# A change to a kernel

A Trainium2 kernel in Tile for eight cores. Each change is traced through the code before it is run; then its result is given, and at the end why.

## The inputs

From the reference program:

~~~python
kernel_name = 'mk_recurrent_d2_jaxref_r8_f7e1cc'
~~~

The reference program's inputs, by name, type and shape, before any split over the cores:

~~~text
L0_attn_x: bfloat16 [4, 256, 256]
L0_attn_Wq: bfloat16 [256, 256]
L0_attn_Wk: bfloat16 [256, 256]
L0_attn_Wv: bfloat16 [256, 256]
L0_attn_Wo: bfloat16 [256, 256]
L0_ffn_router_weight: bfloat16 [16, 256]
L0_ffn_router_bias: bfloat16 [16]
L0_ffn_gate_up_proj: bfloat16 [16, 256, 512]
L0_ffn_gate_up_proj_bias: bfloat16 [16, 512]
L0_ffn_down_proj: bfloat16 [16, 256, 256]
L0_ffn_down_proj_bias: bfloat16 [16, 256]
L1_attn_Wqk: bfloat16 [256, 256]
L1_attn_bqk: bfloat16 [256]
L1_attn_Wv: bfloat16 [256, 256]
L1_attn_bv: bfloat16 [256]
L1_attn_Wu: bfloat16 [256, 256]
L1_attn_bu: bfloat16 [256]
L1_attn_Wo: bfloat16 [256, 256]
L1_attn_bo: bfloat16 [256]
L1_attn_ln_g: bfloat16 [256]
L1_attn_ln_b: bfloat16 [256]
L1_ffn_router_w: bfloat16 [256, 32]
L1_ffn_w_gate: bfloat16 [32, 256, 96]
L1_ffn_w_up: bfloat16 [32, 256, 96]
L1_ffn_w_down: bfloat16 [32, 96, 256]
L1_ffn_ws_gate: bfloat16 [256, 512]
L1_ffn_ws_up: bfloat16 [256, 512]
L1_ffn_ws_down: bfloat16 [512, 256]
~~~

## The kernel

This version passes the check below.

~~~python
import numpy as np
import ml_dtypes
from concourse import mybir
import concourse.bass as bass
AF = mybir.ActivationFunctionType
AL = mybir.AluOpType
AX = mybir.AxisListType
ET = mybir.EngineType
BF = mybir.dt.bfloat16
F16 = mybir.dt.float16
F32 = mybir.dt.float32
NEG = -1.0e30
SILU_CAP = 11.914 / (1.0 + np.exp(-11.914))
def input_shard_spec():
    return {
        "L0_attn_x": (("core_a", "core_b"), None, None),
        "L0_ffn_gate_up_proj": ("hbm", None, None),
        "L0_ffn_gate_up_proj_bias": ("hbm", None),
        "L0_ffn_down_proj": ("hbm", None, None),
    }
def _tables():
    bf = ml_dtypes.bfloat16
    ident = np.eye(128)
    blk = (np.arange(128)[:, None] // 16 == np.arange(128)[None, :] // 16)
    t16 = np.concatenate([ident, blk], 1).astype(np.float16)
    swap = np.zeros((128, 128))
    e = np.arange(128)
    swap[(e // 16) * 16 + (e % 16 + 8) % 16, e] = 1.0
    ip = np.concatenate([ident, swap], 1).astype(bf)
    i = np.arange(128) % 8
    sign = np.where((np.arange(128) % 16) // 8 == 0, -1.0, 1.0)
    inv = 1.0 / 10000.0 ** (i / 8.0)
    colm = (np.arange(128)[:, None] // 16 % 2 == np.arange(2)[None, :]).astype(np.float64)
    csf = np.zeros((128, 514), np.float32)
    key = np.arange(256)
    ang = inv[:, None] * key[None, :]
    csf[:, 0:256] = np.cos(ang)
    csf[:, 256:512] = np.sin(ang) * sign[:, None]
    csf[:, 512:514] = colm
    msk = np.zeros((2, 128, 4, 128))
    sele = np.zeros((2, 128, 2, 128), np.float16)
    for p in range(2):
        q = 2 * np.arange(64) + p
        m = np.where(key[None, 0:128] <= q[:, None], 0.0, NEG)
        for g in range(4):
            for half in range(2):
                msk[p, 32 * g:32 * g + 32, half] = m[32 * half:32 * half + 32]
                for r in range(32):
                    msk[p, 32 * g + r, 2 + half, [32 * half + r, 64 + 32 * half + r]] = 1.0
                sele[p, 32 * g + 8 * p + 4 * half + g, half, :] = 1.0
    selm = np.zeros((128, 4, 128))
    for g in range(4):
        for j in range(4):
            selm[32 * g + j, j, :] = -1.0
    return t16, ip, csf, msk.astype(bf), sele, selm.astype(bf)
def kernel(tc, ins, outs):
    nc = tc.nc
    V, S, G, T, SP = nc.vector, nc.scalar, nc.gpsimd, nc.tensor, nc.sync
    t16_n, ip_n, csf_n, msk_n, sele_n, selm_n = _tables()
    t16_d = nc.inline_tensor(t16_n, name="t16")
    ip_d = nc.inline_tensor(ip_n, name="ip")
    csf_d = nc.inline_tensor(csf_n, name="csf")
    msk_d = nc.inline_tensor(msk_n, name="msk")
    sele_d = nc.inline_tensor(sele_n, name="sele")
    selm_d = nc.inline_tensor(selm_n, name="selm")
    pid = nc.partition_id()
    par = pid % 2
    rap = (pid + 1) % 2
    pair = (pid // 2) * 2
    mate = pair + rap
    with (
        tc.sbuf_pool(name="sb", bufs=1) as sb,
        tc.sbuf_pool(name="wk", bufs=3) as wk,
        tc.psum_pool(name="ps", bufs=1) as pp,
    ):
        def ps(tag, bufs, dt):
            return pp.tile([128, 512 if dt == F32 else 1024], dt, tag=tag, bufs=bufs, name="p" + tag)
        def pM(dt=F32):
            return ps("M", 7, dt)
        def pZ(dt=F32):
            return ps("Z", 1, dt)
        def st(shape, dt, name):
            return sb.tile(shape, dt, name=name)
        oth_all = st([128, 8, 256], BF, "oth_all")
        kv_all = st([128, 8, 256], BF, "kv_all")
        fin = st([128, 8, 256], BF, "fin")
        xt = st([128, 2, 256], BF, "xt")
        SP.dma_start(out=xt[:], in_=ins["L0_attn_x"][0].rearrange("(s p) d -> p s d", p=128))
        ip = st([128, 256], BF, "ip")
        S.dma_start(out=ip[:], in_=ip_d[:, :])
        idb = ip[:, 0:128]
        def wsq(name, eng=SP):
            t = st([128, 2, 256], BF, "w_" + name)
            eng.dma_start(out=t[:], in_=ins[name][:, :].rearrange("(c p) d -> p c d", p=128))
            return t
        wk_ = wsq("L0_attn_Wk")
        t16 = st([128, 256], F16, "t16")
        S.dma_start(out=t16[:], in_=t16_d[:, :])
        id16 = t16[:, 0:128]
        blk = t16[:, 128:256]
        wq_ = wsq("L0_attn_Wq")
        wr = st([16, 256], BF, "wr")
        S.dma_start(out=wr[:], in_=ins["L0_ffn_router_weight"][:, :])
        gub = st([8, 512], BF, "gub")
        S.dma_start(out=gub[:], in_=ins["L0_ffn_gate_up_proj_bias"][:, :])
        rb = st([128, 16], BF, "rb")
        V.memset(rb[:], 0.0)
        wgu = st([128, 8, 2, 512], BF, "wgu")
        wd = st([128, 8, 2, 256], BF, "wd")
        def ld_g(e):
            SP.dma_start(out=wgu[:, e], in_=ins["L0_ffn_gate_up_proj"][e].rearrange("(c p) f -> p c f", p=128))
        def ld_d(e):
            SP.dma_start(out=wd[:, e], in_=ins["L0_ffn_down_proj"][e].rearrange("(f p) h -> p f h", p=128))
        ld_g(0)
        SP.dma_start(out=rb[0:1, :], in_=ins["L0_ffn_router_bias"][:].unsqueeze(0))
        csf = st([128, 514], F32, "csf")
        SP.dma_start(out=csf[:], in_=csf_d[:, :])
        ld_g(1)
        ld_g(2)
        sele = st([128, 2, 128], F16, "sele")
        SP.dma_start(out=sele[:], in_=sele_d[bass.ds(par, 1), :, :, :].rearrange("a p e f -> p (a e) f"))
        ld_g(3)
        msk = st([128, 4, 128], BF, "msk")
        SP.dma_start(out=msk[:], in_=msk_d[bass.ds(par, 1), :, :, :].rearrange("a p e f -> p (a e) f"))
        ld_g(4)
        ld_g(5)
        wv_ = wsq("L0_attn_Wv")
        ld_d(0)
        ld_d(1)
        ld_g(6)
        ld_d(2)
        ld_d(3)
        ld_g(7)
        selm = st([128, 4, 128], BF, "selm")
        SP.dma_start(out=selm[:], in_=selm_d[:, :, :])
        for e in range(4, 8):
            ld_d(e)
        wo_ = wsq("L0_attn_Wo")
        db = st([16, 256], BF, "db")
        SP.dma_start(out=db[:], in_=ins["L0_ffn_down_proj_bias"][:, :])
        xo = st([128, 256], BF, "xo")
        SP.dma_start(out=xo[:], in_=ins["L0_attn_x"][0, bass.ds(par, 128, step=2), :])
        wqk1 = wsq("L1_attn_Wqk")
        wvu1 = st([128, 2, 512], BF, "wvu1")
        SP.dma_start(out=wvu1[:, :, 0:256], in_=ins["L1_attn_Wv"][:, :].rearrange("(c p) d -> p c d", p=128))
        SP.dma_start(out=wvu1[:, :, 256:512], in_=ins["L1_attn_Wu"][:, :].rearrange("(c p) d -> p c d", p=128))
        brow = st([128, 1024], BF, "brow")
        V.memset(brow[:], 0.0)
        for i, n in enumerate(["L1_attn_bqk", "L1_attn_bv", "L1_attn_bu", "L1_attn_bo"]):
            SP.dma_start(out=brow[0:1, 256 * i:256 * i + 256], in_=ins[n][:].unsqueeze(0))
        wr1 = st([128, 2, 32], BF, "wr1")
        SP.dma_start(out=wr1[:], in_=ins["L1_ffn_router_w"][:, :].rearrange("(c p) d -> p c d", p=128))
        wg1 = st([128, 16, 4, 96], BF, "wg1")
        wu1 = st([128, 16, 4, 96], BF, "wu1")
        wd1 = st([128, 24, 256], BF, "wd1")
        wgr = ins["L1_ffn_w_gate"][:, :, :].rearrange("(k u) (p c) i -> (u p) k (c i)", u=2, c=4)
        wur = ins["L1_ffn_w_up"][:, :, :].rearrange("(k u) (p c) i -> (u p) k (c i)", u=2, c=4)
        wdr = ins["L1_ffn_w_down"][:, :, :].rearrange("e i h -> (e i) h").rearrange("(f p) h -> p f h", p=128)
        wsg = st([128, 2, 512], BF, "wsg")
        wsu = st([128, 2, 512], BF, "wsu")
        lng = st([128, 256], BF, "lng")
        lnb = st([128, 256], BF, "lnb")
        def ld_gu(q):
            ks = slice(4 * q, 4 * q + 4)
            SP.dma_start(out=wg1[:, ks].rearrange("p k c i -> p k (c i)"), in_=wgr[:, ks])
            SP.dma_start(out=wu1[:, ks].rearrange("p k c i -> p k (c i)"), in_=wur[:, ks])
        def ld_dn(q):
            SP.dma_start(out=wd1[:, 6 * q:6 * q + 6], in_=wdr[:, 6 * q:6 * q + 6])
        ld_gu(0)
        SP.dma_start(out=wsg[:], in_=ins["L1_ffn_ws_gate"][:, :].rearrange("(c p) d -> p c d", p=128))
        SP.dma_start(out=wsu[:], in_=ins["L1_ffn_ws_up"][:, :].rearrange("(c p) d -> p c d", p=128))
        ld_gu(1)
        nhalf = st([128, 2], F32, "nhalf")
        G.memset(nhalf[:], -0.5)
        wrm = st([128, 512], BF, "wrm")
        G.memset(wrm[:], 0.0)
        onesb = st([128, 128], BF, "onesb")
        V.memset(onesb[:], 0.0)
        V.memset(onesb[0:1, :], 1.0)
        vv = st([128, 2, 256], F16, "vv")
        one16 = st([128, 32], F16, "one16")
        G.memset(one16[:], 1.0)
        with (
            tc.collective(replica_groups=[list(range(8))], shared_outs=[oth_all[:], kv_all[:], fin[:]], sems=6) as cc,
            tc.manual_schedule(engines={ET.PE, ET.Activation, ET.DVE, ET.SP}),
        ):
            sems = list(cc.sems)
            AG = dict(repeat="R p f -> S p R f")
            def xchg(i, out, in_):
                inc = cc.remote_dma_broadcast_einops(out, in_, remote_sem=sems[i], **AG)
                cc.wait_inc(sems[i], inc, acquire=[out])
            S.preload_act_table_set("silu_and_others")
            def warm(n, w=512):
                p_ = pM()
                for _ in range(n):
                    T.matmul(p_[:, 0:w], wrm[:, 0:128], wrm[:, 0:w], start=True, stop=True)
            warm(5)
            def ln_stats(src, n, name):
                stt_ = st([128, n, 6], F32, name + "s")
                mv = st([128, n, 2], F32, name + "mv")
                rs = st([128, n], F32, name + "rs")
                for t in range(n):
                    V.bn_stats(out=stt_[:, t], in_=src(t))
                for t in range(n):
                    V.bn_aggr(out=mv[:, t], in_=stt_[:, t])
                ve = st([128, n], F32, name + "ve")
                V.tensor_scalar(out=ve[:], in0=mv[:, :, 1], scalar1=1e-5, scalar2=None, op0=AL.add)
                G.tensor_tensor(out=rs[:], in0=ve[:], in1=nhalf[:, 0:n], op=AL.pow)
                return mv, rs
            mv, rs = ln_stats(lambda t: xt[:, t], 2, "ln0")
            xn = st([128, 2, 256], F16, "xn")
            for t in range(2):
                V.tensor_scalar(out=xn[:, t], in0=xt[:, t], scalar1=mv[:, t, 0:1], scalar2=rs[:, t:t + 1],
                                op0=AL.subtract, op1=AL.mult)
            def wT2(w, name):
                t = st([128, 2, 2, 2, 128], BF, name)
                ts = []
                for c in range(2):
                    p_ = pM()
                    for e in range(2):
                        T.matmul(p_[:, 256 * e:256 * e + 256], w[:, e, 128 * c:128 * c + 128], ip[:], start=True, stop=True)
                    ts.append(p_)
                def evac(c, on_act):
                    dst = t[:, c].rearrange("p a b k -> p (a b k)")
                    if on_act:
                        S.copy(dst, ts[c][:])
                    else:
                        V.tensor_copy(dst, ts[c][:])
                return t, evac
            wkT, ev_k = wT2(wk_, "wkT")
            pw = pM(BF)
            for c in range(2):
                T.transpose(pw[:, 16 * c:16 * c + 16], wr[:, 128 * c:128 * c + 128], idb[0:16, 0:16])
            ev_k(0, True)
            wrT = st([128, 2, 16], BF, "wrT")
            xT = st([128, 2, 256], F16, "xT")
            xnT = st([128, 2, 256], F16, "xnT")
            pxs = []
            for c in range(2):
                p_ = pM(F16)
                for t in range(2):
                    T.transpose(p_[:, 128 * t:128 * t + 128], xn[:, t, 128 * c:128 * c + 128], id16)
                pto = p_[:, 0:256].rearrange("p (i u) -> p i u", u=2)
                cp = S.copy if c else V.tensor_copy
                for o in range(2):
                    cp(xT[:, c, 128 * o:128 * o + 128].unsqueeze(2), pto[:, :, bass.ds(par if o == 0 else rap, 1)])
                pxs.append(p_)
            V.tensor_copy(wrT[:], pw[:, 0:32].rearrange("p (c e) -> p c e", c=2))
            for c in range(2):
                S.copy(xnT[:, c], pxs[c][:, 0:256])
            ev_k(1, True)
            wqT, ev_q = wT2(wq_, "wqT")
            def router_t(lg, n, nt, name):
                t8 = st([128, nt, 8], F32, name + "t8")
                for t in range(nt):
                    V.max(out=t8[:, t], in_=lg[:, t])
                nm = st([128, nt], F32, name + "nm")
                V.tensor_scalar(out=nm[:], in0=t8[:, :, 0], scalar1=-0.5, scalar2=None, op0=AL.mult)
                tnh = st([128, nt, n], F32, name + "th")
                for t in range(nt):
                    S.activation(out=tnh[:, t], in_=lg[:, t], func=AF.Tanh, scale=0.5, bias=nm[:, t:t + 1])
                return t8, tnh, st([128, nt, n], F32, name + "om")
            def router_e(tnh, om):
                V.tensor_scalar(out=om[:], in0=tnh[:], scalar1=-1.0, scalar2=1.0, op0=AL.mult, op1=AL.add)
                V.reciprocal(om[:], om[:])
                V.scalar_tensor_tensor(out=tnh[:], in0=tnh[:], scalar=1.0, in1=om[:], op0=AL.add, op1=AL.mult)
            def router_b(lg, t8, ex, n, nt, name, fac=None):
                me = st([128, nt, n], F32, name + "me")
                sm = st([128, nt], F32, name + "sm")
                for t in range(nt):
                    V.scalar_tensor_tensor(out=me[:, t], in0=lg[:, t], scalar=t8[:, t, 3:4], in1=ex[:, t], op0=AL.is_ge,
                                           op1=AL.mult, accum_out=sm[:, t:t + 1])
                rc = st([128, nt], F32, name + "rc")
                V.reciprocal(rc[:], sm[:])
                rep = 4 if n == 16 else 1
                o = st([128, nt, rep, 32], F16 if fac is None else F32, name + "o")
                if rep > 1:
                    G.memset(o[:], 0.0)
                for t in range(nt):
                    V.tensor_scalar(out=o[:, t, :, 0:n], in0=me[:, t].unsqueeze(1).broadcast_to([128, rep, n]),
                                    scalar1=rc[:, t:t + 1], scalar2=fac, op0=AL.mult, op1=AL.bypass if fac is None else AL.mult)
                return o
            lg = pM()
            lgv = lg[:, 0:32].rearrange("p (t e) -> p t e", t=2)
            for t in range(2):
                for c in range(2):
                    T.matmul(lgv[:, t], xT[:, c, 128 * t:128 * t + 128], wrT[:, c], start=(c == 0), stop=False)
                T.matmul(lgv[:, t], onesb[:], rb[:], start=False, stop=True)
            gubv = gub[:].rearrange("e (f k g) -> e f k g", f=2, g=2)
            for f in range(2):
                for g in range(2):
                    T.transpose(pw[:, 32 + 16 * f + 8 * g:40 + 16 * f + 8 * g], gubv[:, f, :, g], idb[0:8, 0:8])
            pgb = pw[:, 32:64].rearrange("p (f g e) -> p e f g", f=2, g=2)
            zz = pZ()
            hss = {}
            scb = st([128, 8, 256], F16, "scb")
            def moe_gu(e):
                pg, pu = pM(), pM()
                for dst, gu in ((pg, 0), (pu, 1)):
                    for f in range(2):
                        for c in range(2):
                            T.matmul(dst[:, 256 * f:256 * f + 256],
                                     wgu[:, e, c, 256 * f:256 * f + 256].rearrange("p (k g) -> p k g", g=2)[:, :, gu],
                                     xT[:, c], start=(c == 0), stop=(c == 1))
                return pg, pu
            gls, u1s = {}, {}
            def pair_tile(d, k, name):
                if k not in d:
                    d[k] = wk.tile([128, 2, 512], F16, name=name, bufs=3)
                return d[k]
            def moe_g(e, pg):
                gl = pair_tile(gls, e // 2, "gl")[:, e % 2]
                for f in range(2):
                    S.activation(out=gl[:, 256 * f:256 * f + 256], in_=pg[:, 256 * f:256 * f + 256], func=AF.Silu,
                                 scale=1.702, bias=gbs[:, e, f:f + 1])
            def moe_u(e, pu, on_act):
                u1 = pair_tile(u1s, e // 2, "u1")[:, e % 2]
                for f in range(2):
                    fs = slice(256 * f, 256 * f + 256)
                    if on_act:
                        S.activation(out=u1[:, fs], in_=pu[:, fs], func=AF.Identity, bias=ub[:, e, f:f + 1])
                    else:
                        V.tensor_scalar(out=u1[:, fs], in0=pu[:, fs], scalar1=ub[:, e, f:f + 1], scalar2=8.0, op0=AL.add, op1=AL.min)
            def moe_h(e0, n, pool_mul):
                es = slice(e0 % 2, e0 % 2 + n)
                u1, gl = u1s[e0 // 2][:, es], gls[e0 // 2][:, es]
                u2 = wk.tile([128, 2, 512], F16, name="u2", bufs=2)[:, 0:n]
                V.tensor_scalar(out=u2, in0=u1, scalar1=8.0, scalar2=-6.0, op0=AL.min, op1=AL.max)
                gm = wk.tile([128, 2, 512], F16, name="gm", bufs=2)[:, 0:n]
                V.tensor_scalar(out=gm, in0=gl, scalar1=float(SILU_CAP), scalar2=None, op0=AL.min)
                h = wk.tile([128, 2, 512], F16, name="h", bufs=3)[:, 0:n]
                V.tensor_tensor(out=h, in0=u2, in1=gm, op=AL.mult)
                if pool_mul is None:
                    return h
                moe_hs(e0, n, h, pool_mul)
            def moe_hs(e0, n, h, pool_mul):
                hs = st([128, n, 2, 256], F16, f"hs{e0}")
                (G if pool_mul else V).tensor_tensor(out=hs[:], in0=h.rearrange("p e (f t) -> p e f t", f=2),
                                                     in1=scb[:, e0:e0 + n].unsqueeze(2).broadcast_to([128, n, 2, 256]), op=AL.mult)
                for k in range(n):
                    hss[e0 + k] = hs[:, k]
            def moe_down(e, o, dst):
                for f in range(2):
                    T.matmul(dst[:, 0:256], hss[e][:, f, 128 * o:128 * o + 128], wd[:, e, f],
                             start=(e == 0 and f == 0), stop=(o == 1 and e == 7 and f == 1))
            cos, sin, colm = csf[:, 0:256], csf[:, 256:512], csf[:, 512:514]
            def proj(w, v, rhs, n, dst):
                for m in range(2):
                    for c in range(2):
                        T.matmul(dst[:, m], w[:, c, m, v], rhs(c), start=(c == 0), stop=(c == 1))
            t8, ex, omt = router_t(lgv, 16, 2, "r0")
            gbs = st([128, 8, 2], F32, "gbs")
            V.tensor_scalar(out=gbs[:], in0=pgb[:, :, :, 0], scalar1=1.702, scalar2=None, op0=AL.mult)
            ub = st([128, 8, 2], F32, "ub")
            V.tensor_scalar(out=ub[:], in0=pgb[:, :, :, 1], scalar1=1.0, scalar2=None, op0=AL.add)
            ev_q(0, False)
            ev_q(1, True)
            router_e(ex, omt)
            gu0 = moe_gu(0)
            ka, kb = pM(), pM()
            kav = ka[:].rearrange("p (m k) -> p m k", m=2)
            kbv = kb[:].rearrange("p (m k) -> p m k", m=2)
            proj(wkT, 0, lambda c: xnT[:, c], 256, kav)
            proj(wkT, 1, lambda c: xnT[:, c], 256, kbv)
            qab = pM()
            qav = qab[:].rearrange("p (v m k) -> p v m k", v=2, m=2)
            for v in range(2):
                proj(wqT, v, lambda c: xT[:, c, 0:128], 128, qav[:, v])
            gu1 = moe_gu(1)
            sc = router_b(lgv, t8, ex, 16, 2, "r0")
            pst = pM(F16)
            for t in range(2):
                T.transpose(pst[:, 128 * t:128 * t + 128], sc[:, t].rearrange("p g e -> p (g e)"), id16)
            kt1 = st([128, 2, 256], F32, "kt1")
            kt2 = st([128, 2, 256], F32, "kt2")
            V.tensor_tensor(out=kt1[:], in0=kav, in1=cos.unsqueeze(1).broadcast_to([128, 2, 256]), op=AL.mult)
            V.tensor_tensor(out=kt2[:], in0=kbv, in1=sin.unsqueeze(1).broadcast_to([128, 2, 256]), op=AL.mult)
            kT = st([128, 2, 256], F16, "kT")
            G.tensor_tensor(out=kT[:], in0=kt1[:], in1=kt2[:], op=AL.add)
            scT = st([128, 256], F16, "scT")
            V.tensor_copy(scT[:], pst[:, 0:256])
            cso = csf[:, 0:512].rearrange("p (v i u) -> p v i u", v=2, u=2)
            qt = st([128, 2, 2, 128], F32, "qt")
            for m in range(2):
                V.tensor_tensor(out=qt[:, :, m].unsqueeze(3), in0=qav[:, :, m].unsqueeze(3),
                                in1=cso[:, :, :, bass.ds(par, 1)], op=AL.mult)
            moe_g(0, gu0[0])
            moe_u(0, gu0[1], True)
            moe_g(1, gu1[0])
            moe_u(1, gu1[1], True)
            qT = st([128, 2, 128], F16, "qT")
            V.tensor_tensor(out=qT[:], in0=qt[:, 0], in1=qt[:, 1], op=AL.add)
            def score_bc(half, n_act):
                ts = [pM() for _ in range(4)]
                for g in range(4):
                    rows = slice(32 * g, 32 * g + 32)
                    T.matmul(ts[g][:, 0:256], sele[rows, half], scT[rows, :], start=True, stop=True)
                for g in range(n_act):
                    S.activation(out=scb[:, 4 * half + g], in_=ts[g][:, 0:256], func=AF.Copy, scale=1.0 / 1.702)
                return ts
            def score_ev(half, ts, gs):
                for g in gs:
                    V.tensor_scalar(out=scb[:, 4 * half + g], in0=ts[g][:, 0:256], scalar1=1.0 / 1.702, scalar2=None, op0=AL.mult)
            qbd = st([128, 2, 2, 2, 64], F16, "qbd")
            for j in range(2):
                V.tensor_scalar(out=qbd[:, :, :, j, :], in0=qT[:].rearrange("p c (s q) -> p s c q", s=2),
                                scalar1=colm[:, j:j + 1], scalar2=None, op0=AL.mult)
            mx = st([128, 128], BF, "mx")
            G.memset(mx[:], 0.0)
            def s_mm(slot, gs):
                nk = 128 * (slot + 1)
                ts = {g: pM() for g in gs}
                for c in range(2):
                    for g in gs:
                        rows = slice(32 * g, 32 * g + 32)
                        T.matmul(ts[g][:, nk * c:nk * c + nk], qbd[rows, slot, c].rearrange("p h q -> p (h q)"), kT[rows, c, 0:nk],
                                 start=(c == 0), stop=False)
                vs = {g: ts[g][:, 0:2 * nk].rearrange("p (c k) -> p c k", c=2) for g in gs}
                for half in range(2):
                    for g in gs:
                        rows = slice(32 * g, 32 * g + 32)
                        T.matmul(vs[g][:, :, nk - 128:nk], msk[rows, 2 + half], msk[rows, half:half + 1].broadcast_to([32, 2, 128]),
                                 start=False, stop=(half == 1))
                return vs
            def s_red(slot, vs, gs=None):
                for g in gs or vs:
                    v = vs[g]
                    V.tensor_reduce(out=mx[:, 32 * g + 2 * slot:32 * g + 2 * slot + 2], in_=v, axis=AX.X, op=AL.max)
            pts = {}
            def st_exp(slot):
                nt = slot + 1
                ts = [pM() for _ in range(4)]
                vs = [t[:, 0:256 * nt].rearrange("p (t c k) -> p t c k", t=nt, c=2) for t in ts]
                for kt in range(nt):
                    for c in range(2):
                        for g in range(4):
                            rows = slice(32 * g, 32 * g + 32)
                            T.matmul(vs[g][:, kt, c], kT[rows, c, 128 * kt:128 * kt + 128],
                                     qbd[rows, slot, c].rearrange("p h q -> p (h q)"), start=(kt == 0 and c == 0), stop=False)
                for c in range(2):
                    for g in range(4):
                        rows = slice(32 * g, 32 * g + 32)
                        T.matmul(vs[g][:, :, c], selm[rows, 2 * slot + c], mT[rows].unsqueeze(1).broadcast_to([32, nt, 128]),
                                 start=False, stop=False)
                for half in range(2):
                    for g in range(4):
                        rows = slice(32 * g, 32 * g + 32)
                        qs = slice(32 * half, 32 * half + 32)
                        T.matmul(vs[g][:, slot].rearrange("p c (h q) -> p (c h) q", q=64)[:, :, qs], msk[rows, half],
                                 msk[rows, 2 + half:3 + half, qs].broadcast_to([32, 4, 32]), start=False, stop=(half == 1))
                for g in range(4):
                    e_ = st([128, nt, 2, 2, 64], F16, f"pt{slot}{g}")
                    S.activation(out=e_[:].rearrange("p t c h q -> p (t c h q)"), in_=ts[g][:, 0:256 * nt], func=AF.Exp, scale=0.25)
                    pts[slot, g] = e_
            gu = moe_gu(2)
            moe_g(2, gu[0])
            moe_u(2, gu[1], True)
            score_bc(0, 4)
            gu = moe_gu(3)
            moe_h(0, 2, True)
            moe_g(3, gu[0])
            moe_u(3, gu[1], True)
            vs = s_mm(0, (0, 1, 2, 3))
            s_red(0, vs)
            gu = moe_gu(4)
            moe_g(4, gu[0])
            moe_u(4, gu[1], True)
            va = s_mm(1, (0, 1))
            moe_h(2, 2, True)
            s_red(1, va)
            vb = s_mm(1, (2, 3))
            s_red(1, vb)
            gu = moe_gu(5)
            moe_g(5, gu[0])
            moe_u(5, gu[1], True)
            wvp = pM()
            for c in range(2):
                for e in range(2):
                    T.matmul(wvp[:, 256 * c + 128 * e:256 * c + 128 * e + 128], wv_[:, e, 128 * c:128 * c + 128], idb, start=True, stop=True)
            wvT = st([128, 2, 256], BF, "wvT")
            S.copy(wvT[:].rearrange("p c e -> p (c e)"), wvp[:])
            moe_down(0, 1, zz)
            moe_down(1, 1, zz)
            gu = moe_gu(6)
            moe_g(6, gu[0])
            moe_u(6, gu[1], True)
            ts = score_bc(1, 1)
            score_ev(1, ts, (1,))
            pm = pM(BF)
            T.transpose(pm[:, 0:128], mx[:], idb)
            moe_h(4, 2, True)
            mT = st([128, 128], BF, "mT")
            V.tensor_copy(mT[:], pm[:, 0:128])
            score_ev(1, ts, (2, 3))
            gu = moe_gu(7)
            moe_g(7, gu[0])
            moe_u(7, gu[1], False)
            h6 = moe_h(6, 1, None)
            h7 = moe_h(7, 1, None)
            moe_hs(6, 1, h6, True)
            moe_hs(7, 1, h7, False)
            moe_down(2, 1, zz)
            moe_down(3, 1, zz)
            S.preload_act_table_set("natural_log_exp_and_others")
            st_exp(0)
            zown = pM()
            def own(a, b):
                for e in range(a, b):
                    moe_down(e, 0, zown)
            own(0, 4)
            st_exp(1)
            moe_down(4, 1, zz)
            moe_down(5, 1, zz)
            pv_ = pM()
            for t in range(2):
                for c in range(2):
                    T.matmul(pv_[:, 256 * t:256 * t + 256], xnT[:, c, 128 * t:128 * t + 128], wvT[:, c], start=(c == 0), stop=(c == 1))
            moe_down(6, 1, zz)
            moe_down(7, 1, zz)
            oth = st([128, 256], BF, "oth")
            V.tensor_copy(oth[:], zz[:, 0:256])
            xchg(0, oth_all[:], oth[:])
            V.tensor_copy(vv[:].rearrange("p t d -> p (t d)"), pv_[:])
            V.memset(wg1[:, 8, 0, 0:1], 0.0)
            ot = st([128, 2, 2, 2, 64], F16, "ot")
            def attn_mm(s_, lhs):
                dst = pM()
                for kt in range(s_ + 1):
                    for c in range(2):
                        for g in range(4):
                            T.matmul(dst[32 * g:32 * g + 32, 128 * c:128 * c + 128], lhs(kt, 128 * c + 32 * g),
                                     pts[s_, g][:, kt, c].rearrange("p h q -> p (h q)"),
                                     start=(kt == 0 and c == 0), stop=(kt == s_ and c == 1))
                return dst
            def attn_s(s_):
                return attn_mm(s_, lambda kt, f: one16[:])
            def attn_o(s_):
                return attn_mm(s_, lambda kt, f: vv[:, kt, f:f + 32])
            sms = [st([128, 256], F32, f"sms{s_}") for s_ in range(2)]
            def attn_ln(s_, asum):
                S.activation(out=sms[s_][:], in_=asum[:, 0:256], func=AF.Ln)
            def attn_rc(s_):
                S.activation(out=sms[s_][:], in_=sms[s_][:], func=AF.Exp, scale=-1.0)
            def attn_norm(s_, av):
                av4 = av[:, 0:256].rearrange("p (c h q) -> p c h q", c=2, h=2)
                sm4 = sms[s_][:].rearrange("p (c h q) -> p c h q", c=2, h=2)
                for j in range(2):
                    V.scalar_tensor_tensor(out=ot[:, :, j, s_, :], in0=av4[:, :, j], scalar=colm[:, j:j + 1], in1=sm4[:, :, j],
                                           op0=AL.mult, op1=AL.mult)
            wop = pM()
            for c in range(2):
                for e in range(2):
                    T.matmul(wop[:, 256 * c + 128 * e:256 * c + 128 * e + 128], wo_[:, e, 128 * c:128 * c + 128], idb, start=True, stop=True)
            as0 = attn_s(0)
            as1 = attn_s(1)
            attn_ln(0, as0)
            attn_rc(0)
            attn_ln(1, as1)
            attn_rc(1)
            own(4, 6)
            av0 = attn_o(0)
            av1 = attn_o(1)
            woT = st([128, 2, 256], BF, "woT")
            V.tensor_copy(woT[:].rearrange("p c e -> p (c e)"), wop[:])
            attn_norm(0, av0)
            attn_norm(1, av1)
            own(6, 8)
            T.matmul(zown[:, 0:256], scT[0:16, 0:128], db[:], start=False, stop=True)
            sps = pM()
            for i in range(4):
                j, c = i // 2, i % 2
                T.matmul(sps[:, 0:256], ot[:, c, j].rearrange("p s q -> p (s q)"), woT[:, c], start=(i == 0), stop=(i == 3))
            warm(6)
            pq, pvu = pM(), pM()
            T.matmul(pq[:, 0:256], onesb[:], brow[:, 0:256], start=True, stop=False)
            T.matmul(pvu[:], onesb[:], brow[:, 256:768], start=True, stop=False)
            zs = st([128, 1, 256], F32, "zs")
            V.tensor_tensor(out=zs[:], in0=zown[:, 0:256].unsqueeze(1), in1=oth_all[:, bass.ds(mate, 1), :], op=AL.add)
            th = st([128, 256], F32, "th")
            S.activation(out=th[:], in_=zs[:, 0], func=AF.Tanh, scale=0.5)
            w_ = st([128, 256], F32, "w_")
            V.tensor_tensor(out=w_[:], in0=zs[:, 0], in1=sps[:, 0:256], op=AL.mult)
            y = st([128, 256], F32, "y")
            V.scalar_tensor_tensor(out=y[:], in0=th[:], scalar=1.0, in1=w_[:], op0=AL.add, op1=AL.mult)
            x1 = st([128, 256], F32, "x1")
            xs = st([128, 1], F32, "xs")
            V.scalar_tensor_tensor(out=x1[:], in0=y[:], scalar=0.5, in1=xo[:], op0=AL.mult, op1=AL.add, accum_out=xs[:])
            ld_gu(2)
            ld_dn(0)
            ld_dn(1)
            ld_gu(3)
            ld_dn(2)
            wsd = st([128, 4, 256], BF, "wsd")
            SP.dma_start(out=wsd[:], in_=ins["L1_ffn_ws_down"][:, :].rearrange("(c p) d -> p c d", p=128))
            SP.dma_start(out=lng[:], in_=ins["L1_attn_ln_g"][:].unsqueeze(0).broadcast_to([128, 256]))
            SP.dma_start(out=lnb[:], in_=ins["L1_attn_ln_b"][:].unsqueeze(0).broadcast_to([128, 256]))
            wo1 = wsq("L1_attn_Wo")
            ld_dn(3)
            xc = st([128, 256], BF, "xc")
            V.scalar_tensor_tensor(out=xc[:], in0=xs[:].broadcast_to([128, 256]), scalar=-1.0 / 256, in1=x1[:], op0=AL.mult, op1=AL.add)
            px4 = pM(BF)
            xc4 = xc[:].rearrange("t (p c) -> t c p", c=4)
            for c in range(4):
                for u in range(2):
                    T.transpose(px4[64 * u:64 * u + 64, 128 * c:128 * c + 128], xc4[:, c, :], idb)
            x4 = [st([128, 2, 128], BF, f"x4{i}") for i in range(2)]
            st1 = st([128, 6], F32, "ln1s")
            V.bn_stats(out=st1[:], in_=x1[:])
            S.copy(x4[0][:].rearrange("p c q -> p (c q)"), px4[:, 0:256])
            S.copy(x4[1][:].rearrange("p c q -> p (c q)"), px4[:, 256:512])
            mv1 = st([128, 2], F32, "ln1mv")
            V.bn_aggr(out=mv1[:], in_=st1[:])
            ve1 = st([128, 1], F32, "ln1ve")
            V.tensor_scalar(out=ve1[:], in0=mv1[:, 1:2], scalar1=1e-5, scalar2=None, op0=AL.add)
            rs1 = st([128, 1], F32, "ln1rs")
            G.tensor_tensor(out=rs1[:], in0=ve1[:], in1=nhalf[:, 0:1], op=AL.pow)
            rsh = st([128, 1], F32, "ln1rh")
            G.tensor_scalar(out=rsh[:], in0=rs1[:], scalar1=0.5, scalar2=None, op0=AL.mult)
            xn1 = st([128, 256], F16, "xn1")
            V.tensor_scalar(out=xn1[:], in0=x1[:], scalar1=mv1[:, 0:1], scalar2=rs1[:, 0:1], op0=AL.subtract, op1=AL.mult)
            def m1_half(q, w):
                a, b = pM(), pM()
                for c in range(4):
                    for u, dst in ((0, a), (1, b)):
                        T.matmul(dst[:, 0:384].rearrange("p (k i) -> p k i", i=96), x4[c // 2][64 * u:64 * u + 64, c % 2],
                                 w[64 * u:64 * u + 64, 4 * q:4 * q + 4, c], start=(c == 0), stop=(c == 3))
                return a, b
            def m1_gu(q):
                return {"g": m1_half(q, wg1), "u": m1_half(q, wu1)}
            def m1_silu(t, us=(0, 1)):
                sg_ = []
                for u in us:
                    sgl = wk.tile([128, 384], BF, name="sgl", bufs=4)
                    S.activation(out=sgl[:], in_=t["g"][u][:, 0:384], func=AF.Silu, scale=rs1[:, 0:1])
                    sg_.append(sgl)
                return sg_
            g0 = {"g": m1_half(0, wg1)}
            th0 = []
            for u in range(2):
                t_ = (kt1, kt2)[u][:].rearrange("p m k -> p (m k)")[:, 0:384]
                S.activation(out=t_, in_=g0["g"][u][:, 0:384], func=AF.Tanh, scale=rsh[:, 0:1])
                th0.append(t_)
            px = pM(F16)
            for c in range(2):
                T.transpose(px[:, 128 * c:128 * c + 128], xn1[:, 128 * c:128 * c + 128], id16)
            mine1 = st([128, 2, 128], F16, "mine1")
            V.tensor_copy(mine1[:].rearrange("p c q -> p (c q)"), px[:, 0:256])
            g0["u"] = m1_half(0, wu1)
            for c in range(2):
                T.matmul(pq[:, 0:256], mine1[:, c], wqk1[:, c], start=False, stop=(c == 1))
            for c in range(2):
                T.matmul(pq[:, 256:288], mine1[:, c], wr1[:, c], start=(c == 0), stop=(c == 1))
            lg1 = pq[:, 256:288]
            for c in range(2):
                T.matmul(pvu[:], mine1[:, c], wvu1[:, c], start=False, stop=(c == 1))
            def m1_h(t, sg_, us=(0, 1)):
                hs_ = []
                for u in us:
                    h_ = wk.tile([128, 384], BF, name="h_", bufs=4)
                    V.tensor_tensor(out=h_[:], in0=sg_[u][:], in1=t["u"][u][:, 0:384], op=AL.mult)
                    hs_.append(h_)
                return hs_
            for u in range(2):
                V.scalar_tensor_tensor(out=th0[u], in0=th0[u], scalar=1.0, in1=g0["g"][u][:, 0:384], op0=AL.add, op1=AL.mult)
            t81 = st([128, 8], F32, "r1t8")
            V.max(out=t81[:], in_=lg1)
            eq = st([128, 256], F32, "eq")
            S.activation(out=eq[:], in_=pq[:, 0:256], func=AF.Exp)
            nm1 = st([128, 1], F32, "r1nm")
            V.tensor_scalar(out=nm1[:], in0=t81[:, 0:1], scalar1=-1.0, scalar2=None, op0=AL.mult)
            ex1 = st([128, 32], F32, "r1ex")
            S.activation(out=ex1[:], in_=lg1, func=AF.Exp, bias=nm1[:, 0:1])
            S.preload_act_table_set("silu_and_others")
            hs0 = [wk.tile([128, 384], BF, name="h_", bufs=4) for _ in range(2)]
            def h0(u):
                V.scalar_tensor_tensor(out=hs0[u][:], in0=th0[u], scalar=rsh[:, 0:1], in1=g0["u"][u][:, 0:384], op0=AL.mult, op1=AL.mult)
            h0(0)
            me1 = st([128, 32], F32, "r1me")
            sm1 = st([128, 1], F32, "r1sm")
            V.scalar_tensor_tensor(out=me1[:], in0=lg1, scalar=t81[:, 3:4], in1=ex1[:], op0=AL.is_ge, op1=AL.mult, accum_out=sm1[:])
            V.tensor_scalar(out=eq[:], in0=eq[:], scalar1=1.0, scalar2=-1.0, op0=AL.min, op1=AL.add)
            V.reciprocal(sm1[:], sm1[:])
            qk = st([128, 256], BF, "qk")
            V.scalar_tensor_tensor(out=qk[:], in0=pq[:, 0:256], scalar=0.0, in1=eq[:], op0=AL.max, op1=AL.add)
            cmb = st([128, 32], F32, "cmb")
            V.tensor_scalar(out=cmb[:], in0=me1[:], scalar1=sm1[:, 0:1], scalar2=rs1[:, 0:1], op0=AL.mult, op1=AL.mult)
            h0(1)
            vu = st([128, 512], BF, "vu")
            hw = st([128, 32, 96], BF, "hw")
            hT = st([128, 24, 128], BF, "hT")
            z1 = pZ()
            def m1_el(q, t, pool):
                m1_hw(q, m1_h(t, m1_silu(t)), pool)
            def m1_hw(q, hs_, pool):
                for u in range(2):
                    es = slice(8 * q + u, 8 * q + 8, 2)
                    (G if pool or u == 0 else V).tensor_tensor(out=hw[:, es], in0=hs_[u][:].rearrange("p (k i) -> p k i", i=96),
                                                     in1=cmb[:, es].unsqueeze(2).broadcast_to([128, 4, 96]), op=AL.mult)
            hwf = hw[:].rearrange("p e i -> p (e i)")
            def m1_tr(q, engs=(V, S)):
                for k, eng in enumerate(engs):
                    f0 = 6 * q + 3 * k
                    p_ = pM(BF)
                    for i in range(3):
                        T.transpose(p_[:, 128 * i:128 * i + 128], hwf[:, 128 * (f0 + i):128 * (f0 + i) + 128], idb)
                    dst = hT[:, f0:f0 + 3].rearrange("p f t -> p (f t)")
                    if eng is S:
                        S.copy(dst, p_[:, 0:384])
                    else:
                        V.tensor_copy(dst, p_[:, 0:384])
            def m1_down(f0, n):
                for f in range(f0, f0 + n):
                    T.matmul(z1[:, 0:256], hT[:, f], wd1[:, f], start=(f == 0), stop=(f == 23))
            g1_ = m1_gu(1)
            sg1 = m1_silu(g1_, (0,))
            S.activation(out=vu[:], in_=pvu[:], func=AF.Silu)
            sg1 += m1_silu(g1_, (1,))
            m1_hw(0, hs0, False)
            sg, su = pM(), pM()
            for dst, w in ((sg, wsg), (su, wsu)):
                for f in range(4):
                    for c in range(2):
                        T.matmul(dst[:, 128 * f:128 * f + 128], w[:, c, 128 * f:128 * f + 128], mine1[:, c], start=(c == 0), stop=(c == 1))
            sgs = st([128, 512], F32, "sgs")
            S.activation(out=sgs[:], in_=sg[:], func=AF.Silu)
            hs1 = m1_h(g1_, sg1, (0,))
            pkv = pM()
            for c in range(2):
                T.matmul(pkv[:, 128 * c:128 * c + 128], qk[:, 128 * c:128 * c + 128], vu[:, 128 * c:128 * c + 128], start=True, stop=True)
            kvm = st([128, 2, 128], BF, "kvm")
            V.tensor_tensor(out=kvm[:], in0=pkv[:, 0:256].rearrange("p (c k) -> p c k", c=2),
                            in1=blk.unsqueeze(1).broadcast_to([128, 2, 128]), op=AL.mult)
            xchg(1, kv_all[:], kvm[:].rearrange("p c q -> p (c q)"))
            hs1 += m1_h(g1_, sg1, (1,))
            m1_hw(1, hs1, True)
            pq1 = pM(BF)
            for c in range(2):
                T.transpose(pq1[:, 128 * c:128 * c + 128], qk[:, 128 * c:128 * c + 128], idb)
            qT1 = st([128, 2, 128], BF, "qT1")
            V.tensor_copy(qT1[:].rearrange("p c q -> p (c q)"), pq1[:, 0:256])
            m1_tr(0)
            hsh = st([128, 4, 128], BF, "hsh")
            V.tensor_tensor(out=hsh[:].rearrange("p f q -> p (f q)"), in0=sgs[:], in1=su[:], op=AL.mult)
            g2_ = m1_gu(2)
            m1_down(0, 6)
            m1_el(2, g2_, True)
            po = pM()
            for c in range(2):
                for i in range(2):
                    T.matmul(po[:, 128 * c:128 * c + 128], qT1[:, c], kv_all[:, bass.ds(pair + i, 1), 128 * c:128 * c + 128],
                             start=(i == 0), stop=(i == 1))
            m1_tr(1)
            mvo, rso = ln_stats(lambda t: po[:, 0:256], 1, "lno")
            gu_ = st([128, 256], BF, "gu_")
            V.tensor_tensor(out=gu_[:], in0=vu[:, 256:512], in1=lng[:], op=AL.mult)
            bu_ = st([128, 256], BF, "bu_")
            V.tensor_tensor(out=bu_[:], in0=vu[:, 256:512], in1=lnb[:], op=AL.mult)
            g3_ = m1_gu(3)
            on1 = st([128, 256], BF, "on1")
            V.tensor_scalar(out=on1[:], in0=po[:, 0:256], scalar1=mvo[:, 0, 0:1], scalar2=rso[:, 0:1], op0=AL.subtract, op1=AL.mult)
            m1_el(3, g3_, False)
            m1_tr(2, (S, S))
            o1a = st([128, 256], BF, "o1a")
            V.tensor_tensor(out=o1a[:], in0=on1[:], in1=gu_[:], op=AL.mult)
            m1_down(6, 6)
            for f in range(4):
                T.matmul(z1[:, 0:256], hsh[:, f], wsd[:, f], start=False, stop=False)
            m1_down(12, 3)
            o1 = st([128, 256], BF, "o1")
            V.tensor_tensor(out=o1[:], in0=o1a[:], in1=bu_[:], op=AL.add)
            m1_tr(3)
            po1 = pM(BF)
            for c in range(2):
                T.transpose(po1[:, 128 * c:128 * c + 128], o1[:, 128 * c:128 * c + 128], idb)
            o1T = st([128, 2, 128], BF, "o1T")
            V.tensor_copy(o1T[:].rearrange("p c q -> p (c q)"), po1[:, 0:256])
            m1_down(15, 9)
            ps1 = pM()
            for c in range(2):
                T.matmul(ps1[:, 0:256], o1T[:, c], wo1[:, c], start=(c == 0), stop=False)
            T.matmul(ps1[:, 0:256], onesb[:], brow[:, 768:1024], start=False, stop=True)
            g1 = st([128, 256], F32, "g1")
            S.activation(out=g1[:], in_=z1[:, 0:256], func=AF.Silu)
            y1 = st([128, 256], F32, "y1")
            V.tensor_tensor(out=y1[:], in0=g1[:], in1=ps1[:, 0:256], op=AL.mult)
            ob = st([128, 256], BF, "ob")
            V.tensor_tensor(out=ob[:], in0=y1[:], in1=x1[:], op=AL.add)
            for hh in range(4):
                xchg(2 + hh, fin[32 * hh:32 * hh + 32], ob[32 * hh:32 * hh + 32])
            ov = outs[0][:, :, :].rearrange("b (p u) d -> p b (u d)", u=2)
            fv = fin[:].rearrange("p (b u) d -> p b (u d)", u=2)
            for hh in range(4):
                hs_ = slice(32 * hh, 32 * hh + 32)
                (SP, S)[hh % 2].dma_start(out=ov[hs_], in_=fv[hs_])
~~~

## The check

Each version is built for the chip and then run in the instruction-level simulator with its race detector on. The run must end, and the outputs must be finite and agree with the reference within bounds. A version can fail by a data race, a semaphore race, a deadlock, NaN or inf, wrong values, a read of memory that it has not written, or a refusal by the build. The simulator fills memory that was never written with NaN and refuses most reads of bytes that still belong to an earlier tile. Tile gives a tile its slot at its first write; tiles of one tag take their slots in the order in which the code first writes them, while other ready work may be reordered; a deadlock over slots is found when the kernel is built.

## Change 1, to the kernel above

~~~diff
--- before.py
+++ after.py
@@ -390,17 +390,18 @@
             moe_u(1, gu1[1], True)
             qT = st([128, 2, 128], F16, "qT")
             V.tensor_tensor(out=qT[:], in0=qt[:, 0], in1=qt[:, 1], op=AL.add)
-            def score_bc(half, n_act):
-                ts = [pM() for _ in range(4)]
-                for g in range(4):
+            def score_bc(half):
+                ts = [pM(), pM()]
+                for g in (0, 2, 1, 3):
                     rows = slice(32 * g, 32 * g + 32)
-                    T.matmul(ts[g][:, 0:256], sele[rows, half], scT[rows, :], start=True, stop=True)
-                for g in range(n_act):
-                    S.activation(out=scb[:, 4 * half + g], in_=ts[g][:, 0:256], func=AF.Copy, scale=1.0 / 1.702)
+                    T.matmul(ts[g // 2][:, 256 * (g % 2):256 * (g % 2) + 256], sele[rows, half], scT[rows, :], start=True, stop=True)
                 return ts
-            def score_ev(half, ts, gs):
-                for g in gs:
-                    V.tensor_scalar(out=scb[:, 4 * half + g], in0=ts[g][:, 0:256], scalar1=1.0 / 1.702, scalar2=None, op0=AL.mult)
+            def score_ev(half, ts, k, on_act):
+                dst = scb[:, 4 * half + 2 * k:4 * half + 2 * k + 2].rearrange("p e t -> p (e t)")
+                if on_act:
+                    S.activation(out=dst, in_=ts[k][:], func=AF.Copy, scale=1.0 / 1.702)
+                else:
+                    V.tensor_scalar(out=dst, in0=ts[k][:], scalar1=1.0 / 1.702, scalar2=None, op0=AL.mult)
             qbd = st([128, 2, 2, 2, 64], F16, "qbd")
             for j in range(2):
                 V.tensor_scalar(out=qbd[:, :, :, j, :], in0=qT[:].rearrange("p c (s q) -> p s c q", s=2),
@@ -455,7 +456,9 @@
             gu = moe_gu(2)
             moe_g(2, gu[0])
             moe_u(2, gu[1], True)
-            score_bc(0, 4)
+            ts = score_bc(0)
+            score_ev(0, ts, 0, True)
+            score_ev(0, ts, 1, True)
             gu = moe_gu(3)
             moe_h(0, 2, True)
             moe_g(3, gu[0])
@@ -484,14 +487,14 @@
             gu = moe_gu(6)
             moe_g(6, gu[0])
             moe_u(6, gu[1], True)
-            ts = score_bc(1, 1)
-            score_ev(1, ts, (1,))
+            ts = score_bc(1)
+            score_ev(1, ts, 0, True)
             pm = pM(BF)
             T.transpose(pm[:, 0:128], mx[:], idb)
             moe_h(4, 2, True)
             mT = st([128, 128], BF, "mT")
             V.tensor_copy(mT[:], pm[:, 0:128])
-            score_ev(1, ts, (2, 3))
+            score_ev(1, ts, 1, False)
             gu = moe_gu(7)
             moe_g(7, gu[0])
             moe_u(7, gu[1], False)
~~~

### Trace

1. Hunks, in order.
 - Hunk 1 rewrites `score_bc`. It takes two `pM()` tiles (tag M, 7 slots, one 2 KiB bank each) instead of four. Its matmuls go in the order g = 0, 2, 1, 3, and g writes columns `256 * (g % 2)` onward of `ts[g // 2]`. The ACT loop leaves the function. `score_ev` now takes `(half, ts, k, on_act)` and writes two experts of `scb` in one instruction.
 - Hunk 2, half 0: `score_bc(0)`, then two ACT evacuations.
 - Hunk 3, half 1: `score_bc(1)`, then `score_ev(1, ts, 0, True)` on ACT.
 - Hunk 4, half 1: `score_ev(1, ts, 1, False)` on DVE, after the `mT` copy.
 - No semaphore, DMA or SBUF allocation changes.

2. Index map of `score_bc(0)`, by hand.
 - g=0: `ts[0][:, 0:256]`, operands at partitions 0–31.
 - g=2: `ts[1][:, 0:256]`, partitions 64–95.
 - g=1: `ts[0][:, 256:512]`, partitions 32–63.
 - g=3: `ts[1][:, 256:512]`, partitions 96–127.

 Evacuation k=0 writes `scb[:, 0:2]` and k=1 writes `scb[:, 2:4]`. Expert 2k + (g % 2) with k = g // 2 equals g, so each expert receives its own scores. For half 1 the base is 4, giving experts 4,5 and 6,7. `sele[rows, half]` selects row 32g + 8·par + 4·half + g, a row of the same partition group as before. The values are placed correctly.

3. Shapes. `scb` is [128, 8, 256] F16, so `dst` is a contiguous [128, 512] view. `ts[k][:]` is [128, 512] F32, exactly 2048 bytes, one bank. Each matmul writes 256 columns and stays within its bank. ACT and DVE each read one PSUM operand and write F16 to SBUF, and neither writes a narrow type into PSUM. These operands are legal.

4. Does `start=True` of the second matmul in a bank damage the first? For `ts[0]`, g=1 arrives with `start=True` after g=0. Per the Trainium skill's "PSUM — Partial Sum Buffer", such a matmul clears the written bits of the whole bank in its quadrants but leaves the data. Neither matmul is accumulated onto later. Taken alone, the sums of g=0 would survive, and columns 256:512 are overwritten by g=1.

5. Can the two writers of one bank be in flight together? The lines are
 `for g in (0, 2, 1, 3):`
 `T.matmul(ts[g // 2][:, 256 * (g % 2):256 * (g % 2) + 256], sele[rows, half], scT[rows, :], start=True, stop=True)`.
 - `rows = slice(32 * g, 32 * g + 32)` makes the contraction 32 partitions, and its start selects the row strip of the array. So g=0 runs in row tile 0 and g=1 in row tile 32.
 - Both write all 128 output partitions, so they meet in the same quadrants of the same bank.
 - The Trainium skill's "TensorE: Matmul & The Clock Gate" gives about 4 ns between starts of matmuls in different row groups, which then run concurrently.
 - A matmul of 256 columns streams for 256 / 2.4 ≈ 107 ns warm, or about 213 ns cold. With g=0 starting at 0, g=2 starts near 4 ns and g=1 near 8 ns, while g=0 still has most of its stream left. Likewise g=3 starts near 12 ns, while g=2 is still writing `ts[1]`.

6. Does the order 0, 2, 1, 3 separate them? It puts one matmul to another bank between the two, and that matmul uses a third row strip. It occupies none of the strips of g=0 or g=1 and delays g=1 by one issue only. Matmuls complete in issue order, but that does not keep g=1 from starting before g=0 has drained. No full-height matmul sits among the four. The order thins the adjacency without closing the overlap.

7. Does anything else order them? Both are TensorE instructions on tiles of one allocation and touch disjoint columns, so no data dependency joins them. Even a tracked same-bank pair on TensorE receives queue order only, which is insufficient across row tiles. No semaphore wait lies between them. The PSUM page states that different row tiles cannot access one bank at the same time and that software must synchronise them. It reports error 1004 at four or more fp32 columns per matmul; here there are 256. The suspicion therefore stands: an unordered pair of writes to one bank, and `score_bc` runs twice, with two such pairs each time.

8. Comparison with the removed form: `ts = [pM() for _ in range(4)]` with `ts[g][:, 0:256]` gave each row strip its own bank. `s_mm` and `st_exp` also index their tiles by g, and `m1_half` sends u=0 to `a` and u=1 to `b`. The matmuls of `attn_mm` do share `dst`, but they contract over 128 rows and differ in column strips, which may share a bank. So no printed precedent closes step 7.

9. Slots. `score_bc` now takes two M slots instead of four, so pressure falls. In half 1, `ts[1]` stays live past `pm` until DVE reads it after the `mT` copy. Its matmul and the `pm` transpose come earlier in PE order, and `moe_gu(7)` follows. PE needs nothing later than itself for DVE to reach that read, so no cycle over slots arises.

10. Read before write on `scb`. `moe_h(0, 2, True)` and `moe_h(2, 2, True)` read experts 0–3 after both half-0 evacuations. `moe_h(4, 2, True)` reads 4,5, written by ACT at k=0. `moe_hs(6, …)` and `moe_hs(7, …)` read 6,7 after the DVE evacuation at k=1. Every slice has its writer earlier in program order, and cross-engine waits come from the tracked tile. Both callers use the new signatures.

11. ACT and DVE neighbours: the ACT copy of `ts[0]` waits for the matmuls on that bank, and the DVE read of `ts[1]` touches a different bank. No engine-against-engine bank conflict is added. Copy is present in every table set, so no switch arises.

12. Weighing. Indices, operands, slots and order of `scb` all hold. The fault is the pair g=0 / g=1 in `ts[0]`, repeated by g=2 / g=3 in `ts[1]`. It is met first at `score_bc(0)`, and its operands and issue order are fixed on PE. The forecast is a PSUM bank conflict between row tiles, reported as a race. The remaining doubt is whether the check models the overlap once another matmul stands between the two.

Verdict before the run: it fails with a data race (chance of passing: 13 in 100).

### Result

The version failed with a data race.

~~~text
concourse.bass_interp.WorkerRaceCondition: Worker process crashed during simulation: 1 (exit code 1), 2 (exit code 1), 3 (exit code 1), 4 (exit code 1), 5 (exit code 1), 6 (exit code 1), 7 (exit code 1), 8 (exit code 1)
Worker 1 raised bass_rust.PsumBankConflict: PSUM bank conflict (core 0): PE WRITE(pM_387) and the earlier PE WRITE(pM_387) both use PSUM bank 3, partitions 0-31, and nothing orders them: the earlier instruction is PE instruction #144 and engine PE is only synchronized with PE instructions through #126. PSUM collision: two Tensor Engine matmuls from different row tiles (stationary operands at SBUF partitions 0 and 32, tiling mode 32x128) write the same PSUM bank quadrant (partitions 0-127 and 0-127) without ordering. The PE array runs different row tiles of one tiling mode concurrently; on trn2 [cut]
Prior Instruction I-389 :  PE Matmult wait:S[Activation_88]>=15 out=[dt.float32@pM_387_set:[[512, 128], [1, 256]]] in=[dt.float16@scT_349_set:[[256, 32], [1, 256]], dt.float16@sele_137_set:[[256, 32], [1, 128]]] start_tensor_calc=True stop_tensor_calc=True tile_size=(32, 128) tile_position=(0, 0) ldweights=False  layer=timed_kernel
Current Instruction I-391 :  PE Matmult out=[dt.float32@pM_387_set+256:[[512, 128], [1, 256]]] in=[dt.float16@scT_349_set+8192:[[256, 32], [1, 256]], dt.float16@sele_137_set+8192:[[256, 32], [1, 128]]] start_tensor_calc=True stop_tensor_calc=True tile_size=(32, 128) tile_position=(32, 0) ldweights=False  update:S[PE_88]+=3 layer=timed_kernel
Prior Instruction Traceback:
File "kernel.py", line 459, in kernel
ts = score_bc(0)
File "kernel.py", line 397, in score_bc
T.matmul(ts[g // 2][:, 256 * (g % 2):256 * (g % 2) + 256], sele[rows, half], scT[rows, :], start=True, stop=True)
~~~

## Trying a fix

Steps 5 and 7 found this fault: I-389 is g=0 at `tile_position=(0, 0)`, I-391 is g=1 at `(32, 0)`, both writing `pM_387` in bank 3. A repair must place each bank's two selectors in one row tile; regrouping `sele` does so for all four banks.

~~~diff
--- before.py
+++ after.py
@@ -48,5 +48,5 @@
                 for r in range(32):
                     msk[p, 32 * g + r, 2 + half, [32 * half + r, 64 + 32 * half + r]] = 1.0
-                sele[p, 32 * g + 8 * p + 4 * half + g, half, :] = 1.0
+                sele[p, 32 * g + 8 * p + 2 * g + half, half, :] = 1.0
     selm = np.zeros((128, 4, 128))
     for g in range(4):
@@ -394,6 +394,7 @@
                 ts = [pM(), pM()]
                 for g in (0, 2, 1, 3):
-                    rows = slice(32 * g, 32 * g + 32)
-                    T.matmul(ts[g // 2][:, 256 * (g % 2):256 * (g % 2) + 256], sele[rows, half], scT[rows, :], start=True, stop=True)
+                    r = 2 * half + g // 2
+                    rows = slice(32 * r, 32 * r + 32)
+                    T.matmul(ts[g // 2][:, 256 * (g % 2):256 * (g % 2) + 256], sele[rows, g % 2], scT[rows, :], start=True, stop=True)
                 return ts
             def score_ev(half, ts, k, on_act):
~~~

Half 0 uses row tiles 0 and 32, half 1 uses 64 and 96, one tile per bank, so queue order suffices as in `s_mm`. The selected expert is 2r + g % 2 = 4·half + g, and `scT` repeats all 16 experts in each group, so values stay. `sele` keeps its size. The main risk is a second fault hidden by the first, in slots or the wide evacuations; both traced sound, so a pass is likely. Chance of passing: 92 in 100.

The patched version passed the check.

The run confirms the cure: in each half both writes to a bank now come from one row tile, and the values still agree with the reference. It adds no wait and keeps the two wide evacuations. A half now uses two row tiles instead of four. The try says that a repair must place a bank's two selectors in one row tile, which is too strict: a wait between the two writes, or one bank per row tile as before the change, also removes the fault. The run tested the table row and the slice only together, and not on a chip.

## Why change 1 failed

The deciding rule stands in the Trainium skill's page "PSUM — Partial Sum Buffer" and in the message: matmuls of different row tiles may not write one bank quadrant at the same time, and software must order them. Before the change, four tiles from `pM()` gave each row tile its own bank.

A chip would be harmed as well: the page measured error 1004 for such writes at four or more fp32 columns.

The trace in hindsight. Steps 5 to 7 decided it and hold. Step 1 miscounts the diff, which has three hunks: its hunks 3 and 4 are one. The result settles step 12's doubt about a matmul standing between the two: the checker still reports the pair. The concurrency times in step 5 rest on the skill page's figures and were not measured here. Step 7's pair in `ts[1]` (g=2 and g=3) and both pairs of half 1 were not reached by the failing run; the patched version has none of them, since each bank there takes both writes from one row tile.

To carry over. When matmuls whose operands take fewer than 128 rows are packed into fewer PSUM banks, list for each bank and 32-partition quadrant the start partitions of the operands of the matmuls that write it: two different row tiles of one tiling mode need more than queue order between them, such as a wait, and a row-tiled matmul to another bank in between is not enough.
